# A change to a kernel

A Trainium2 kernel in raw Bass. Each change is traced through the code before it is run; then its result is given, and at the end why.

## The inputs

From the reference program:

~~~python
kernel_name = 'mk_seq_preln_d4_jaxref_r8_e7dad8'
~~~

The reference program's inputs, by name, type and shape:

~~~text
L0_attn_x: float32 [1, 2048, 128]
L0_attn_decay_logit: float32 [128]
L0_attn_W: float32 [128, 128]
L0_attn_b: float32 [128]
L0_attn_conv_w: float32 [128, 1, 5]
L0_attn_conv_b: float32 [128]
L0_ffn_gate_w: float32 [16, 128]
L0_ffn_w1: float32 [16, 128, 64]
L0_ffn_w3: float32 [16, 128, 64]
L0_ffn_w2: float32 [16, 64, 128]
L1_attn_W_qkv: float32 [128, 384]
L1_attn_ln_gamma: float32 [8]
L1_attn_ln_beta: float32 [8]
L1_attn_W_proj: float32 [128, 128]
L1_attn_b_proj: float32 [128]
L1_ffn_gate_w: float32 [16, 128]
L1_ffn_w_gate: float32 [16, 128, 64]
L1_ffn_w_up: float32 [16, 128, 64]
L1_ffn_w_down: float32 [16, 64, 128]
L1_ffn_ws_gate: float32 [128, 64]
L1_ffn_ws_up: float32 [128, 64]
L1_ffn_ws_down: float32 [64, 128]
L2_attn_W_qkva: float32 [384, 128]
L2_attn_gamma: float32 [128]
L2_ffn_Wg: float32 [128, 8]
L2_ffn_bg: float32 [8]
L2_ffn_W1: float32 [8, 128, 256]
L2_ffn_b1: float32 [8, 256]
L2_ffn_W2: float32 [8, 256, 128]
L2_ffn_b2: float32 [8, 128]
L3_attn_proj_mat: float32 [8, 128]
L3_attn_wq: float32 [128, 128]
L3_attn_bq: float32 [128]
L3_attn_wk: float32 [128, 128]
L3_attn_bk: float32 [128]
L3_attn_wv: float32 [128, 128]
L3_attn_bv: float32 [128]
L3_attn_wo: float32 [128, 128]
L3_attn_bo: float32 [128]
L3_attn_ln1_g: float32 [128]
L3_attn_ln1_b: float32 [128]
L3_attn_w1: float32 [128, 512]
L3_attn_b1: float32 [512]
L3_attn_w2: float32 [512, 128]
L3_attn_b2: float32 [128]
L3_attn_ln2_g: float32 [128]
L3_attn_ln2_b: float32 [128]
L3_ffn_W1: float32 [128, 512]
L3_ffn_b1: float32 [512]
L3_ffn_W2: float32 [512, 128]
L3_ffn_b2: float32 [128]
~~~

## The kernel

This version passes the check below. Parts that the changes do not touch are left out, as marked.

~~~python
from contextlib import ExitStack
import numpy as np
import concourse.bass as bass
from concourse import mybir
F32 = mybir.dt.float32
F32R = mybir.dt.float32r
U32 = mybir.dt.uint32
ALU = mybir.AluOpType
ACT = mybir.ActivationFunctionType
AX = mybir.AxisListType
P = 128
T = 2048
CH = 512
# ... lines 14 to 39 left out
MADE = [("wt0s", 128), ("taps", TAPS * 128), ("wqk1c", 256)]
# ... lines 41 to 103 left out
def build(nc, x_in, w_split, w_exact, w_raw, out):
    with ExitStack() as ctx:
# ... lines 106 to 112 left out
        Z = sb("Z", [P, NC * TL, P])
        PAD = TAPS // 2
        XH = sb("XH", [P, T + 2 * PAD], F32R)
        XL = sb("XL", [P, T + 2 * PAD], F32R)
# ... lines 117 to 121 left out
        XN = sb("XN", [P, TL, P])
# ... lines 123 to 140 left out
        R = bank("route_bank")
# ... lines 142 to 222 left out
        qkv_full = sem("qkv_full")
        v_copied = sem("v_copied")
        v_turned = sem("v_turned")
        v_placed = sem("v_placed")
# ... lines 227 to 232 left out
        qk_read = sem("qk_read")
# ... lines 234 to 244 left out
        al_ready = sem("al_ready")
# ... lines 246 to 282 left out
        def wh(name, a=0, n=P):
            o = SPLIT_AT[name][0] + a
            return WH[:, o:o + n], WL[:, o:o + n]
# ... lines 286 to 288 left out
        def front_dve(v, chain, n, c, pos):
            m = count(n, c)
            src = front_source(n)
# ... lines 292 to 299 left out
            if pos == 0:
# ... lines 301 to 304 left out
                read_stats(lambda j: src[:, c * TL + j, :], True)
            if pos == 1:
# ... lines 307 to 309 left out
                dst = (lambda j: Z[:, c * TL + j, :]) if n == 6 else (lambda j: XN[:, j, :])
                for j in range(TL):
                    i = nc.vector.tensor_scalar(dst(j), src[:, c * TL + j, :], mv[:, j, 0:1],
# ... lines 313 to 330 left out
            f = ROUTED.get(n)
# ... lines 332 to 335 left out
            Rv = R[:, 0:TL * E].rearrange("p (t e) -> p t e", t=TL)
# ... lines 337 to 400 left out
        def front_act(a, chain, n, c, pos):
            m = count(n, c)
            if pos == 2:
# ... lines 404 to 408 left out
                elif n in (6, 7):
# ... lines 410 to 414 left out
            f = ROUTED.get(n)
# ... lines 416 to 419 left out
            if pos == 4:
                a.wait_ge(logits_t, r + 1)
                bias = raw("bg2")[0:E, :] if n == 5 else zero[0:E, :]
                nc.scalar.activation(YL[0:E, :], R[0:E, :], ACT.Identity, bias=bias).then_inc(logits_sb, 1)
            if pos == 6:
                Rv = R[:, 0:TL * E].rearrange("p (t e) -> p t e", t=TL)
# ... lines 426 to 432 left out
            if pos == 10:
                a.wait_ge(weights_t, r + 1)
                nc.scalar.activation(SCT[0:2 * NH, bass.ds(c % 2 * CH, CH)], R[0:2 * NH, :], ACT.Copy)\
# ... lines 436 to 480 left out
        def front_pe(pe, n, c, pos):
# ... lines 482 to 492 left out
            f = ROUTED.get(n)
# ... lines 494 to 497 left out
            if pos == 4:
                pe.wait_ge(xl_ready, m + 1)
                if n == 3 and c == 0:
                    pe.wait_ge(v_placed, 2 * NC)
# ... lines 502 to 504 left out
                mm3(R[:, :], wh(f"gate{(n - 1) // 2}"), (chunk(XH, c, PAD), chunk(XL, c, PAD)), True, True)\
                    .then_inc(logits_t, 1)
            if pos == 5:
                pe.wait_ge(logits_sb, r + 1)
                for j in range(TL):
                    i = nc.tensor.transpose(R[:, j * E:(j + 1) * E], YL[0:E, j * P:(j + 1) * P],
                                            ident[0:E, 0:E])
                i.then_inc(logits_tok, 1)
            if pos == 10:
                pe.wait_ge(weights_tok, r + 1)
                for j in range(TL):
                    i = nc.tensor.transpose(R[0:2 * NH, j * P:(j + 1) * P],
                                            SC2[:, j * 2 * NH:(j + 1) * 2 * NH], ident)
                i.then_inc(weights_t, 1)
        def mm3(dst, w, x, start, stop):
            nc.tensor.matmul(dst, w[0], x[0], start=start, stop=False)
            nc.tensor.matmul(dst, w[0], x[1], start=False, stop=False)
            return nc.tensor.matmul(dst, w[1], x[0], start=False, stop=stop)
# ... lines 523 to 533 left out
        def tail_dve(v, chain, t, c):
# ... lines 535 to 539 left out
            elif t == 7:
# ... lines 541 to 552 left out
        AO = [buf[0], buf[1]]
        MO = [buf[2], buf[3]]
# ... lines 555 to 581 left out
        def hooks(f, c, b, hook, tail_late):
            if late_start(f, c, b):
                hook(LATE_NORM)
            for pos in STEPS_AT[f.blocks].get(b, ()):
# ... lines 586 to 590 left out
        def ffn_pe(pe, f, c, hook):
# ... lines 592 to 601 left out
            def up(c, b):
                n = block_no(f, c, b)
                xs = (chunk(XH, c, PAD), chunk(XL, c, PAD))
                if in_stage(f, c, b, 2):
                    pe.wait_ge(act_done, n - 1)
                mm3(G[n % 2][:, :], wh(f.up, b * P), xs, True, True).then_inc(first_full, 1)
                if f.gate:
                    if in_stage(f, c, b, 2):
                        pe.wait_ge(mul_done, n - 1)
                    mm3(U[n % 2][:, :], wh(f.gate, b * P), xs, True, True).then_inc(second_full, 1)
# ... lines 612 to 622 left out
            def down(c, b):
                n = block_no(f, c, b)
                if b == 0:
                    y_bank_free(pe, f.tail, c)
                    if f.experts == 8:
                        s = SCT[0:2 * NH, bass.ds(c % 2 * CH, CH)]
                        bh, bl = wh("b2_2")
# ... lines 630 to 632 left out
                mm3(Y[:, :], wh(f.down, b * P), (rbuf[n % 2][:, :], rbuf[2 + n % 2][:, :]),
# ... lines 634 to 643 left out
        def ffn_act(a, chain, f, c, hook):
# ... lines 645 to 663 left out
            def result(c):
                yt_free(a, f.tail, c)
                a.wait_ge(down_done, block_no(f, c, f.blocks - 1) + 1)
                bias = {"ffn3": raw("b2_3"), "ffn4": raw("fb2")}.get(f.key, zero)
# ... lines 668 to 680 left out
        def ffn_dve(v, chain, f, c, hook):
# ... lines 682 to 690 left out
            def weigh(c, b):
# ... lines 692 to 695 left out
                src = MO[n % 2] if f.gate else AO[n % 2]
                if b == f.plain_block:
                    nc.vector.tensor_copy(HO[n % 3], src).then_inc(h_ready, 1)
                else:
                    v.wait_ge(spread_full, f.spread0 + f.spread * c + b // f.spread_every + 1)
                    nc.vector.tensor_tensor(HO[n % 3], src, SP[:, :], ALU.mult).then_inc(h_ready, 1)
            def split(c, b):
                n = block_no(f, c, b)
                v.wait_ge(act_done, n + 1)
                if in_stage(f, c, b, 2):
                    v.wait_ge(down_done, n - 1)
                nc.vector.tensor_copy(rbuf[n % 2][:, :], AO[n % 2]).then_inc(hh_ready, 1)
                if not low_on_pool(f, c, b):
                    low(nc.vector, v, f, n)
            for b in range(f.blocks):
                if f.gate:
                    gate(c, b)
                    for at_ in lagged(f, c, b, 1):
                        weigh(*at_)
                elif f.dense:
                    split(c, b)
                else:
                    weigh(c, b)
                if not f.dense and (c, b) == (NC - 1, f.blocks - 1):
                    for k in (2, 1):
                        low(nc.vector, v, f, block_no(f, c, f.blocks - k))
                hooks(f, c, b, hook, 1)
        def low(e_, eng, f, n):
            eng.wait_ge(hh_ready, n + 1)
            if e_ is nc.vector and n:
                eng.wait_ge(hl_ready, n)
            e_.tensor_tensor(rbuf[2 + n % 2][:, :], AO[n % 2] if f.dense else HO[n % 3],
                             rbuf[n % 2][:, :].bitcast(F32), ALU.subtract).then_inc(hl_ready, 1)
        def low_on_pool(f, c, b):
            return c * f.blocks + b < NC * f.blocks - 2
        def ffn_pool(g, chain, f, c, hook, work):
            for b in range(f.blocks):
                for at_ in lagged(f, c, b, 0 if f.dense else 2):
                    if low_on_pool(f, *at_):
                        low(nc.gpsimd, g, f, block_no(f, *at_))
                hooks(f, c, b, hook, 0)
                if b % 3 == 2:
                    work()
        def stage0_pe(pe, c, hook):
            if c == 0:
                pe.wait_ge(made_ready, 1)
                pe.wait_ge(x32_ready, NC)
            pe.wait_ge(xl_ready, min(c + 2, NC))
            bank_, e = (Y, SP)[c % 2][:, :], c % 2
            if c >= 2:
                pe.wait_ge(yt_ready, c - 1)
            for k in range(TAPS):
                mm3(bank_, wh("taps", k * P), (chunk(XH, c, k), chunk(XL, c, k)), k == 0, False)
            pe.wait_ge(s_low, c + 1)
            mm3(bank_, wh("wt0s"), (rbuf[e][:, :], rbuf[2 + e][:, :]), False, True).then_inc(y_full, 1)
        def stage0_act(a, chain, c, hook):
            yt_free(a, 0, c)
            a.wait_ge(y_full, c + 1)
            nc.scalar.activation(YT[:, :], (Y, SP)[c % 2][:, :], ACT.Identity, bias=bias0).then_inc(yt_ready, 1)
        def stage0_dve(v, chain, c, hook):
            e = c % 2
            if hook and c < 2:
                return
            if c >= 2:
                v.wait_ge(y_full, c - 1)
            nc.vector.tensor_copy(rbuf[e][:, :], chunk(S0, c)).then_inc(s_high, 1)
            v.wait_ge(s_high, c + 1)
            nc.vector.tensor_tensor(rbuf[2 + e][:, :], chunk(S0, c), rbuf[e][:, :].bitcast(F32), ALU.subtract)\
                .then_inc(s_low, 1)
        UN = 2 * TL
        NU = NC * UN
        HU = NH // 2
        GR = 2 * NH
        QN = [S0[:, 0:CH], S0[:, CH:2 * CH]]
        KN = [S0[:, 2 * CH:3 * CH], S0[:, 3 * CH:4 * CH]]
        Zf = Z[:, :, :].rearrange("p a b -> p (a b)")
        AT = [Zf[:, 0:CH], Zf[:, CH:2 * CH]]
        qc, kc = Zf[:, 2 * CH:3 * CH], Zf[:, 3 * CH:4 * CH]
        KM = [B[:, 4 * k_:4 * k_ + 4, :].rearrange("p a b -> p (a b)").rearrange("p (h t) -> p h t", h=NH)
              for k_ in range(2)]
        PRB = [buf[8], buf[9]]
        PT = [buf[10], buf[11]]
# ... lines 778 to 787 stand in the diff
                pe.wait_ge(piece_ready, READY_AT["wv1"])
            if b != 4:
                if b < 7:
                    attn_prepare_pe(pe, 0, b if b < 4 else b - 1)
                else:
                    attn_values_pe(pe, 0, 0)
        def attn_early_act(a, b):
            if b < 4:
                attn_prepare_act(a, 0, b)
            if b == 7:
                attn_values_act(a, 0, 0)
        def attn_early_dve(v, b):
            if b == 3:
                attn_prepare_dve(v, 0, 2)
            if b == 6:
                attn_prepare_dve(v, 0, 4)
        def attn_prepare_pe(pe, c, step):
            xs = (chunk(XH, c, PAD), chunk(XL, c, PAD))
# ... lines 806 to 817 stand in the diff
                nc.tensor.matmul(R[0:GR, :], raw("mean_k"), sqk, start=True, stop=False)
                nc.tensor.matmul(R[0:GR, :], raw("mean_q"), sqq, start=False, stop=True).then_inc(var_full, 1)
            if step == 3:
                if c:
                    y_bank_free(pe, 2, c - 1)
                else:
                    pe.wait_ge(var_read, 1)
                mm3(VQ(c)[:, :], wh("wv1"), xs, True, True).then_inc(qkv_full, 1)
            if step == 4:
                if not c:
                    pe.wait_ge(v_copied, 1)
                pe.wait_ge(rstd_qk, c + 1)
                nc.tensor.matmul(R[:, :], raw("spread_k")[0:GR, :], rstd, start=True, stop=True).then_inc(rstd_full, 1)
            if step == (4 if c else 5):
                if c:
                    pe.wait_ge(v_copied, c + 1)
                else:
                    pe.wait_ge(qk_read, 1)
                nc.tensor.matmul(VQ(c)[:, :], raw("spread_q")[0:GR, :], rstd, start=True, stop=True).then_inc(rstd_full, 1)
        def attn_values_pe(pe, c, half):
            pe.wait_ge(v_copied, c + 1)
            if half == 0:
                pe.wait_ge(qk_read, 2 * c + 2)
            else:
                pe.wait_ge(v_placed, 2 * c + 1)
            for w in range(4):
                i = nc.tensor.transpose(R[:, w * P:(w + 1) * P],
                                        VTD[:, 4 * half + w, :, :].rearrange("p s t -> p (s t)"), ident)
# ... lines 846 to 852 stand in the diff
                nc.scalar.activation(sq, src[:, :], ACT.Square)
                nc.scalar.activation(dst, src[:, :], ACT.Copy).then_inc(centred, 1)
            if step == 2:
                a.wait_ge(var_full, c + 1)
                if c >= 2:
                    a.wait_ge(al_ready, c - 1)
                nc.scalar.activation(sdev, R[0:GR, :], ACT.Sqrt, bias=epsv[0:GR, :]).then_inc(var_read, 1)
            if step == 3:
                a.wait_ge(qkv_full, 3 * c + 3)
                if c:
                    a.wait_ge(v_turned, 2 * c)
                for s_ in range(2):
                    i = nc.scalar.activation(VTD[:, :, s_, :], VQ(c)[:, :].rearrange("p (w t) -> p w t", t=WIN), ACT.Copy)
                i.then_inc(v_copied, 1)
        def attn_values_act(a, c, half):
            a.wait_ge(v_turned, 2 * c + half + 1)
            if c:
                a.wait_ge(o_full, UN * (c - 1) + 4 * half + 4)
            src = R[:, :].rearrange("p (i w q h d) -> p i w q h d", i=2, w=2, q=HU, h=2)
            for s_ in range(2):
                rows = slice(64 * s_, 64 * s_ + 64)
                for i_ in range(2):
                    for w in range(2):
                        i = nc.scalar.activation(VB[rows, 2 * half + i_, :, w, s_, 0:HD],
                                                 src[rows, i_, w, :, s_, :], ACT.Copy)
            i.then_inc(v_placed, 1)
        def attn_prepare_dve(v, c, step):
            if step == 2:
                v.wait_ge(var_read, c + 1)
                nc.vector.reciprocal(rstd, sdev).then_inc(rstd_qk, 1)
            if step == 4:
                for k, (bank_, x, dst) in enumerate(((R, kc, KN), (VQ(c), qc, QN))):
                    v.wait_ge(rstd_full, 2 * c + k + 1)
                    v.wait_ge(centred, 2 * c + 2)
                    nc.vector.tensor_tensor(x, x, bank_[:, :], ALU.mult).then_inc(qk_read, 1)
                    v.wait_ge(qk_read, 2 * c + k + 1)
                    if c >= 2:
                        v.wait_ge(s_full, UN * (c - 1))
                    nc.vector.tensor_scalar(dst[c % 2], x, raw("ln_g1"), raw("ln_b1"), ALU.mult, ALU.add)\
                        .then_inc(qk_ready, 1)
        def attn_mask(eng, tile):
            c, i_ = tile // TL, tile % TL
            if tile >= NC * TL:
                return
            heads, done = {nc.vector: (range(0, 8), masked_dve), nc.gpsimd: (range(8, 12), masked_pool),
                           nc.scalar: (range(12, 16), masked_act)}[eng]
            eng.wait_ge(qk_ready, 2 * c + 1)
            if tile >= 2:
                eng.wait_ge(s_full, 2 * (tile - 2) + (1 if eng is nc.vector else 2))
            for h in heads:
                dst, src = KM[tile % 2][:, h, :], KN[c % 2][:, i_ * P:(i_ + 1) * P]
                if eng is nc.scalar:
                    i = eng.activation(dst, src, ACT.Copy, scale=raw("head_mask", h, 1))
                else:
                    i = eng.tensor_scalar(dst, src, raw("head_mask", h, 1), None, ALU.mult)
            i.then_inc(done, 1)
        def attn_pe(pe, c, hook):
            def scores(N):
                if N >= NU:
                    return
                tile, u = N // 2, N % 2
                c_, i_ = tile // TL, tile % TL
                for done in ((masked_pool, masked_act) if u else (masked_dve,)):
                    pe.wait_ge(done, tile + 1)
                if N % UN == 0:
                    pe.wait_ge(qk_ready, 2 * c_ + 2)
                if N >= 2:
                    pe.wait_ge(s_read, N - 1)
                for w in range(2):
                    tok = slice(i_ * P + w * WIN, i_ * P + (w + 1) * WIN)
                    i = nc.tensor.matmul(G[u][w * WIN:(w + 1) * WIN, :], QN[c_ % 2][:, tok],
                                         KM[tile % 2][:, HU * u:HU * u + HU, w * WIN:(w + 1) * WIN],
                                         start=True, stop=True)
                i.then_inc(s_full, 1)
            def turn(N):
                u = N % 2
                pe.wait_ge(p_ready, N + 1)
                if N >= 2:
                    pe.wait_ge(pt_ready, N - 1)
                for q in range(4):
                    i = nc.tensor.transpose(U[u][:, q * P:(q + 1) * P], PRB[u][:, q * P:(q + 1) * P], ident)
                i.then_inc(p_turned, 1)
            def weigh(N):
                tile, u = N // 2, N % 2
                pe.wait_ge(pt_ready, N + 1)
                if N % (UN // 2) == 0:
                    pe.wait_ge(v_placed, N // (UN // 2) + 1)
                if u == 0 and tile:
                    pe.wait_ge(o_read, tile)
                for q in range(4):
                    pr = 4 * u + q
                    i = nc.tensor.matmul(SP[:, pr * 36:(pr + 1) * 36], PT[u][:, q * P:(q + 1) * P],
                                         VB[:, tile % TL, pr, :, :, :].rearrange("p a b d -> p (a b d)"),
                                         start=True, stop=True)
                i.then_inc(o_full, 1)
            nxt = c + 1 < NC
            if c == 0:
                body_start(pe, 2, 0)
                scores(0)
            for n in range(UN):
                N = c * UN + n
                if n == 6 and nxt:
                    attn_prepare_pe(pe, c + 1, 4)
                if N:
                    turn(N - 1)
                scores(N + 1)
                if N >= 2:
                    weigh(N - 2)
                if n == 0:
                    attn_values_pe(pe, c, 1)
                    if c == 0:
                        hook(-1)
                if n == 3 and c:
                    attn_turn_pe(pe, c - 1)
# ... lines 967 to 974 stand in the diff
                turn(NU - 1)
                weigh(NU - 2)
                weigh(NU - 1)
                attn_turn_pe(pe, c)
                hook(10)
                attn_project_pe(pe, c)
# ... lines 981 to 987 stand in the diff
            if c + 1 < NC:
                pe.wait_ge(qk_read, 2 * c + 4)
            for j in range(TL):
                i = nc.tensor.transpose(Y[:, j * P:(j + 1) * P], AT[c % 2][:, j * P:(j + 1) * P], ident)
            i.then_inc(a_turned, 1)
        def attn_project_pe(pe, c):
            pe.wait_ge(piece_ready, READY_AT["wproj"])
            pe.wait_ge(al_ready, c + 1)
            mm3(Y[:, :], wh("wproj"), (rbuf[0][:, :], rbuf[1][:, :]), True, True).then_inc(y_full, 1)
        def attn_out_act(a, c):
            a.wait_ge(a_turned, c + 1)
            if c:
                a.wait_ge(al_ready, c)
            nc.scalar.activation(A32w, Y[:, :], ACT.Copy).then_inc(a32_ready, 1)
        def attn_project_act(a, c):
            yt_free(a, 2, c)
            a.wait_ge(y_full, count_y(2, c) + 1)
            nc.scalar.activation(YT[:, :], Y[:, :], ACT.Identity, bias=raw("bproj")).then_inc(yt_ready, 1)
        def attn_project_dve(v, c):
            v.wait_ge(a32_ready, c + 1)
            if c:
                v.wait_ge(y_full, count_y(2, c))
            nc.vector.tensor_copy(rbuf[0][:, :], A32w).then_inc(ah_ready, 1)
            v.wait_ge(ah_ready, c + 1)
            nc.vector.tensor_tensor(rbuf[1][:, :], A32w, rbuf[0][:, :].bitcast(F32), ALU.subtract)\
                .then_inc(al_ready, 1)
        def attn_act(a, chain, c, hook):
            nxt = c + 1 < NC
            def probs(N):
                a.wait_ge(s_read, N + 1)
                nc.scalar.activation(PRB[N % 2], PRB[N % 2], ACT.Exp).then_inc(p_ready, 1)
            def evac(N):
                a.wait_ge(p_turned, N + 1)
                if N >= 2:
                    a.wait_ge(o_full, N - 1)
                nc.scalar.activation(PT[N % 2], U[N % 2][:, :], ACT.Copy).then_inc(pt_ready, 1)
            if c == 0:
                body_start(a, 2, 0)
                attn_mask(nc.scalar, 0)
            for n in range(UN):
                N = c * UN + n
                probs(N)
                if N:
# ... lines 1031 to 1043 stand in the diff
                attn_values_act(a, c + 1, 0)
            else:
                evac(NU - 1)
                attn_out_act(a, c)
                hook(10)
                attn_project_act(a, c)
        def attn_dve(v, chain, c, hook):
            nxt = c + 1 < NC
            def finish(tile):
                v.wait_ge(o_full, 2 * tile + 2)
                c_, i_ = tile // TL, tile % TL
                O = SP[:, 0:HU * 36].rearrange("p (q w h d) -> p q w h d", q=HU, w=2, h=2)
                for w in range(2):
                    rows = slice(64 * w, 64 * w + 64)
                    i = nc.vector.reciprocal(orec[rows, :].rearrange("p (q h) -> p q h", h=2),
                                             O[rows, :, w, :, HD])
                chain(i)
                for w in range(2):
                    rows = slice(64 * w, 64 * w + 64)
                    for h2 in range(2):
                        i = nc.vector.tensor_tensor(
                            AT[c_ % 2][rows, i_ * P:(i_ + 1) * P].rearrange("p (q h d) -> p q h d", h=2, d=HD)[:, :, h2, :],
                            O[rows, :, w, h2, 0:HD],
                            bcast(orec[rows, :].rearrange("p (q h) -> p q h", h=2)[:, :, h2].unsqueeze(2),
                                  [64, HU, HD]), ALU.mult)
                i.then_inc(o_read, 1)
            if c == 0:
                body_start(v, 2, 0)
                attn_mask(nc.vector, 0)
            for n in range(UN):
                N = c * UN + n
                u = n % 2
                v.wait_ge(s_full, N + 1)
                Sv = G[u][:, :].rearrange("p (h k) -> p h k", k=WIN)
                chain(nc.vector.tensor_reduce(amax[:, HU * u:HU * u + HU], Sv, AX.X, ALU.max))
                if N >= 2:
                    v.wait_ge(p_turned, N - 1)
                nc.vector.tensor_tensor(PRB[u].rearrange("p (h k) -> p h k", k=WIN), Sv,
                                        bcast(amax[:, HU * u:HU * u + HU].unsqueeze(2), [P, HU, WIN]), ALU.subtract)\
# ... lines 1083 to 1096 stand in the diff
            if not nxt:
                finish(NU // 2 - 2)
                finish(NU // 2 - 1)
                attn_project_dve(v, c)
        def attn_pool(g, chain, c, hook, work):
            if c == 0:
# ... lines 1103 to 1112 stand in the diff
            if c == 0:
                body_start(eng, 4, 0)
            elif c >= 2:
                eng.wait_ge(yt_ready, count(4, c - 1))
        def scan_pe(pe, c, hook):
            scan_start(pe, c)
            xs = (chunk(XH, c, PAD), chunk(XL, c, PAD))
            pe.wait_ge(piece_ready, READY_AT["wqkva"])
            pe.wait_ge(xl_ready, count(4, c) + 1)
            for k in range(3):
                mm3(SB[c % 2][k][:, :], wh("wqkva", (2 - k) * P), xs, True, True).then_inc(scan_in, 1)
        def scan_act(a, chain, c, hook):
            scan_start(a, c)
            a.wait_ge(scan_in, 3 * c + 1)
            nc.scalar.activation(buf[c % 2], SB[c % 2][0][:, :], ACT.Sigmoid).then_inc(sig_ready, 1)
        def scan_dve(v, chain, c, hook):
            scan_start(v, c)
            v.wait_ge(sig_ready, c + 1)
            v.wait_ge(scan_in, 3 * c + 2)
            chain(nc.vector.tensor_tensor_scan(buf[2], buf[c % 2], SB[c % 2][1][:, :], 0.0 if c == 0 else carry,
                                               ALU.mult, ALU.add))
            chain(nc.vector.tensor_copy(carry, buf[2][:, CH - 1:CH]))
            v.wait_ge(scan_in, 3 * c + 3)
            yt_free(v, 4, c)
            nc.vector.tensor_tensor(YT[:, :], buf[2], SB[c % 2][2][:, :], ALU.mult).then_inc(yt_ready, 1)
        UL = 16
        UALL = 2 * NC * UL
        TB = [G[0], G[1], U[0]]
        AHEAD = len(TB)
        def PB(cp):
            return U[1] if cp else R
        TURNED = [U[1], TN]
        KVB = [SP, R]
        OB = [SP, R]
        MB = [buf[0], buf[1]]
        RB = [buf[2], buf[3]]
        AB = [buf[4], buf[5]]
        SN = [buf[6], buf[7]]
        CS = [buf[8], buf[9]]
        P32 = [buf[10], buf[11]]
        FH, FL = wh("w1_2", 0, 4 * CH)
        V4 = STG[:, 0:2, :]
        A32 = VT3 = STG[:, 2, :]
        KS = [[t_[:, k:k + CH] for t_ in wh("keys_parts", 0, 2 * CH) for k in (0, CH)],
              [FH[:, k * CH:(k + 1) * CH] for k in range(4)]]
        TURN = 2.0 * float(np.pi)
        VSTEP = 4
        def proj_no(cp, s_):
            return min(cp, NC) * 5 + max(0, cp - NC) * 4 + s_
        def lin_proj_pe(pe, cp, s_):
            c = cp % NC
            xs = (chunk(XH, c, PAD), chunk(XL, c, PAD))
            k = proj_no(cp, s_)
            if s_ == 0:
                pe.wait_ge(xl_ready, count(6, c) + 1)
            if k:
                pe.wait_ge(proj_sb, k)
            else:
                pe.wait_ge(weights_sb, FFN2.router0 + NC)
            if cp and s_ == 0:
                pe.wait_ge(v4_ready, min(cp, NC))
            if s_ == VSTEP:
                mm3(PB(cp)[:, :], wh("wv3"), xs, True, True).then_inc(proj_full, 1)
            else:
                mm3(PB(cp)[:, :], wh("wk3" if cp < NC else "wq3", s_ * P), xs, True, True).then_inc(proj_full, 1)
        def lin_turn_pe(pe, cp):
            k = proj_no(cp, VSTEP)
            pe.wait_ge(proj_sb, k + 1)
            for j in range(TL):
                i = nc.tensor.transpose(PB(cp)[:, j * P:(j + 1) * P], VT3[:, j * P:(j + 1) * P], ident)
            i.then_inc(vt_turned, 1)
        def lin_turn_act(a, cp):
            k = proj_no(cp, VSTEP)
            a.wait_ge(vt_turned, cp + 1)
            if cp >= 2:
                a.wait_ge(unit_used, UL * (cp - 1))
            nc.scalar.activation(V4[:, cp % 2, :], PB(cp)[:, :], ACT.Copy).then_inc(v4_ready, 1)
        def lin_proj_act(a, cp, s_):
            k = proj_no(cp, s_)
            a.wait_ge(proj_full, k + 1)
# ... lines 1193 to 1201 left out
        def lin_split(e_, g, cp, s_):
# ... lines 1203 to 1207 left out
            dst, lo = KS[cp % 2][s_], slice(P // 2, P)
            if cp:
                nc.gpsimd.tensor_scalar(dst, P32[s_ % 2], 1.0, 0.0, ALU.mult, ALU.add).then_inc(ks_high, 1)
            else:
                nc.vector.tensor_copy(dst, P32[s_ % 2]).then_inc(ks_high, 1)
            g.wait_ge(ks_high, 4 * cp + s_ + 1)
            e_.tensor_tensor(dst[lo, :], P32[s_ % 2][lo, :], dst[lo, :].bitcast(F32), ALU.subtract)\
# ... lines 1215 to 1232 left out
        def lin_use(pe, q):
            cp, n = q // UL, q % UL
            if cp < NC:
# ... lines 1236 to 1239 left out
                for s_, src in enumerate((CS, SN)):
# ... lines 1241 to 1244 left out
                    i = nc.tensor.matmul(KVB[s_][rows, :], V4[:, cp % 2, i_ * P + 32 * g_:i_ * P + 32 * g_ + 32],
                                         src[q % 2], start=q < 4, stop=q >= NC * UL - 4)
                i.then_inc(unit_used, 1)
            else:
# ... lines 1249 to 1255 left out
                for s_, src in enumerate((CS, SN)):
# ... lines 1257 to 1260 left out
                    i = nc.tensor.matmul(OB[c % 2][rows, :], KVT[:, s_, j, rows], src[q % 2],
# ... lines 1262 to 1330 left out
        def lin_hooks(n, hook, tail_at, steps):
            if n == tail_at:
                hook(-1)
            for pos in steps.get(n, ()):
# ... lines 1335 to 1413 left out
        def output_act(a, c):
# ... lines 1415 to 1417 left out
            else:
                a.wait_ge(al_ready, NC + c)
            nc.scalar.activation(A32[:, :], OB[c % 2][:, :], ACT.Copy).then_inc(oq_read, 1)
        def project_pe(pe, c):
            y_bank_free(pe, 6, c)
            pe.wait_ge(al_ready, NC + c + 1)
            mm3(Y[:, :], wh("wo3"), (rbuf[0][:, :], rbuf[1][:, :]), True, True).then_inc(y_full, 1)
# ... lines 1425 to 1428 left out
        def project_dve(v, c):
# ... lines 1430 to 1434 left out
            nc.vector.tensor_tensor(rbuf[1][:, :], A32[:, :], rbuf[0][:, :].bitcast(F32), ALU.subtract)\
                .then_inc(al_ready, 1)
# ... lines 1437 to 1458 left out
        def walk(which, eng, chain, do_front, do_tail):
            late = False
            for body, c, tail, norm, route in slots():
                was_late, late = late, body in ("stage0", "scan") or isinstance(body, Ffn) and body.dense
                late_norm = norm if not late else route if was_late else None
                def hook(pos):
# ... lines 1465 to 1467 left out
                    elif pos >= EARLY:
# ... lines 1469 to 1472 left out
                    elif pos == LATE_NORM:
                        do_front(body.norm, 1, 2)
                        do_front(body.norm, 1, 3)
                    elif pos == LATE_ROUTE:
# ... lines 1477 to 1499 left out
        def _(sp):
# ... lines 1501 to 1505 left out
            for i, (_, kind, _, _, col, n) in enumerate(PIECES):
                if i >= STAGES:
                    sp.wait_ge(piece_ready, i - STAGES + 1)
                src = w_split if kind == "split" else w_exact
                sp.dma_start(STG[:, i % STAGES, 0:n], src[:, col:col + n]).then_inc(piece_loaded[i % STAGES], 16)
# ... lines 1511 to 1516 left out
        def _(g):
# ... lines 1518 to 1544 left out
            for body, c, tail, norm, route in slots():
# ... lines 1546 to 1548 left out
                limit = {"stage0": 0, FFN0: 1, "attn": 2, FFN1: 2, "scan": 3, FFN2: 3}.get(body, 3)
                if isinstance(body, Ffn):
                    ffn_pool(g, chain, body, c, hook, lambda: work(limit))
                elif body in ("keys", "queries"):
                    lin_pool(g, c + (NC if body == "queries" else 0), hook)
                elif body == "attn":
# ... lines 1555 to 1708 left out
~~~

## The check

Each version is built for the chip and then run in the instruction-level simulator with its race detector on. The run must end, and the outputs must be finite and agree with the reference within bounds. A version can fail by a data race, a semaphore race, a deadlock, NaN or inf, wrong values, a read of memory that it has not written, or a refusal by the build. The simulator fills memory that was never written with NaN and refuses most reads of bytes that still belong to an earlier tile.

## Change 1, to the kernel above

~~~diff
--- before.py
+++ after.py
@@ -778,10 +778,11 @@
         WK = sb("WK", [P, 3, CH])
         sqq, sqk = WK[:, 0, :], WK[:, 1, :]
         sdev, rstd = WK[0:GR, 2, :], WK[0:GR, 0, :]
-        A32w = WK[:, 2, :]
+        A32w = WK[:, 1, :]
         VTD = KVT[:, :, :, :].rearrange("p s j m -> p (s j m)").rearrange("p (w s t) -> p w s t", s=2, t=WIN)
         def VQ(c):
             return Y if c else R
+        PREPARE_AT = {1: 0, 2: 1, 3: 2, 5: 3}
         def attn_early_pe(pe, b):
             if b == 0:
                 pe.wait_ge(made_ready, 2)
@@ -806,12 +807,14 @@
             if step == 0:
                 pe.wait_ge(xl_ready, count(2, c) + 1)
                 if c:
-                    pe.wait_ge(v_placed, 2 * c)
+                    pe.wait_ge(qk_read, 2 * c)
                 else:
                     pe.wait_ge(weights_sb, FFN0.router0 + NC)
-                mm3(R[:, :], wh("wqk1c", 0), xs, True, True).then_inc(qkv_full, 1)
+                mm3(VQ(c)[:, :], wh("wqk1c", 0), xs, True, True).then_inc(qkv_full, 1)
             if step == 1:
                 pe.wait_ge(centred, 2 * c + 1)
+                if c:
+                    pe.wait_ge(v_placed, 2 * c)
                 mm3(R[:, :], wh("wqk1c", P), xs, True, True).then_inc(qkv_full, 1)
             if step == 2:
                 pe.wait_ge(centred, 2 * c + 2)
@@ -846,7 +849,7 @@
             i.then_inc(v_turned, 1)
         def attn_prepare_act(a, c, step):
             if step in (0, 1):
-                src, sq, dst = ((R, sqq, qc), (R, sqk, kc))[step]
+                src, sq, dst = ((VQ(c), sqq, qc), (R, sqk, kc))[step]
                 a.wait_ge(qkv_full, 3 * c + 1 + step)
                 if c and step == 0:
                     a.wait_ge(qk_ready, 2 * c)
@@ -967,8 +970,8 @@
                 if n == 4 and c:
                     attn_project_pe(pe, c - 1)
                 attn_hooks(n, c, hook, 5)
-                if n in (2, 3, 4, 5) and nxt:
-                    attn_prepare_pe(pe, c + 1, n - 2)
+                if n in PREPARE_AT and nxt:
+                    attn_prepare_pe(pe, c + 1, PREPARE_AT[n])
                 if n == 7 and nxt:
                     attn_values_pe(pe, c + 1, 0)
             if not nxt:
@@ -981,7 +984,7 @@
         def attn_hooks(n, c, hook, tail_at):
             if n == tail_at and c:
                 hook(-1)
-            for pos in {2: (11, 2, 3, 4)}.get(n, (n if n < 2 else n + 2,)):
+            for pos in {0: (0,), 1: (4,), 2: (1, 5), 3: (11, 2, 6), 4: (3, 7), 5: (8,), 6: (9,)}.get(n, ()):
                 hook(pos)
         def attn_turn_pe(pe, c):
             pe.wait_ge(o_read, (c + 1) * TL)
@@ -1031,13 +1034,13 @@
                     evac(N - 1)
                 if n == 1:
                     attn_values_act(a, c, 1)
-                if n == 3 and c:
-                    attn_out_act(a, c - 1)
                 if n == 4 and c:
                     attn_project_act(a, c - 1)
                 attn_hooks(n, c, hook, 5)
-                if n in (2, 3, 4, 5) and nxt:
-                    attn_prepare_act(a, c + 1, n - 2)
+                if n in PREPARE_AT and nxt:
+                    attn_prepare_act(a, c + 1, PREPARE_AT[n])
+                if n == 3 and c:
+                    attn_out_act(a, c - 1)
                 if n % 2 == 0:
                     attn_mask(nc.scalar, c * TL + n // 2 + 1)
             if nxt:
@@ -1083,14 +1086,14 @@
                     .then_inc(s_read, 1)
                 if n == 6 and nxt:
                     attn_prepare_dve(v, c + 1, 4)
+                if n == 4 and c:
+                    attn_project_dve(v, c - 1)
                 if u == 0:
                     if N >= 4:
                         finish(N // 2 - 2)
                     attn_mask(nc.vector, N // 2 + 1)
                 if n == 0 and c == 0:
                     hook(-1)
-                if n == 3 and c:
-                    attn_project_dve(v, c - 1)
                 attn_hooks(n, c, hook, 6)
                 if n == 5 and nxt:
                     attn_prepare_dve(v, c + 1, 2)
@@ -1103,10 +1106,10 @@
                 body_start(g, 2, 0)
                 attn_mask(nc.gpsimd, 0)
             for n in range(UN):
-                attn_hooks(n, c, hook, 4)
                 if n % 2 == 0:
                     attn_mask(nc.gpsimd, c * TL + n // 2 + 1)
-                elif n > 1:
+                attn_hooks(n, c, hook, 4)
+                if n % 2 and n > 1:
                     work()
         SB = [(U[0], G[1], G[0]), (U[1], SP, Y)]
         def scan_start(eng, c):
~~~

### Trace

1. The diff, hunk by hunk.
 - `A32w` moves from `WK[:, 2, :]` to `WK[:, 1, :]`, which is `sqk`. `PREPARE_AT = {1: 0, 2: 1, 3: 2, 5: 3}` is new.
 - PE prepare step 0: the wait becomes `qk_read, 2 * c`, and the destination becomes `VQ(c)` (Y when c > 0). Step 1 gains `v_placed, 2 * c`.
 - ACT prepare step 0 reads `VQ(c)`.
 - PE attention loop: steps 0, 1, 2, 3 move from n = 2, 3, 4, 5 to n = 1, 2, 3, 5.
 - `attn_hooks`: new table of positions per n.
 - ACT loop: same step moves, and `attn_out_act(a, c - 1)` goes from before the hooks to after the prepare call at n = 3.
 - DVE loop: `attn_project_dve(v, c - 1)` moves from n = 3 to n = 4, before `finish`.
 - Pool loop: mask before hooks, and `work()` keeps its condition n odd and above 1.

2. The alias of `A32w` and `sqk`. Does the copy overwrite squares that PE still needs? PE reads `sqk` in the `mean_k` matmul, and the `mean_q` matmul after it increments `var_full`. ACT step 2 waits `var_full, c + 1`, and `attn_out_act` now follows it on ACT. The Trainium skill's TensorE page says matmuls complete in program order, so that count covers the `sqk` read. In the last body there is no prepare, and the preceding body's step 2 already waited. The write side is ordered.

3. The reverse direction: does step 1 for chunk k (in body k-1, n = 2) write `sqk` while DVE still reads the earlier `A32w`? The earlier copy is `attn_out_act(k-3)` in body k-2. In that body at n = 4, `attn_project_act(k-3)` waits for `y_full`, which PE raises after `al_ready, k-2`; DVE raises that with the subtraction that reads `A32w`. ACT is therefore past the read before it reaches body k-1. For k = 3: `attn_out_act(0)`, `al_ready` 1, project in body 1, `sqk` written in body 2. This is covered.

4. Bank Y in step 0. Body 0, n = 1, prepares chunk 1: `qk_read >= 2` is met by the two increments of chunk 0. `scores(1)` has already waited `masked_act >= 1`, which ACT raises after its body start. In body 1, step 0 of chunk 2 writes Y at n = 1 after `qk_read >= 4`, so the `spread_q` product of chunk 1 has been read. ACT's copy of Y raises `centred`; PE waits `centred, 5` in step 1 at n = 2, before `attn_turn_pe(0)` writes Y at n = 3. The new Y use is ordered by printed waits, apart from the omitted body of `y_bank_free`.

5. Now the ACT order at n = 3, with the unchanged lines of step 2:
 `if c >= 2:` / `a.wait_ge(al_ready, c - 1)` / `nc.scalar.activation(sdev, R[0:GR, :], ACT.Sqrt, ...)`.
 That wait guarded `sdev` against the old `A32w`, which shared slot 2. It is still there. What meets it now? `al_ready` is raised in attention only by `attn_project_dve`, once per chunk, so value k-1 for prepared chunk k needs `attn_project_dve(k-2)`. The count starts from zero for attention: `attn_project_pe` waits `al_ready, c + 1`, and the later linear part waits `NC + c + 1`.

6. Body c = 0 first: prepared chunk is 1, so `c >= 2` is false and no wait is made. `attn_out_act` is also skipped because `if n == 3 and c`. Body 0 gets past this place.

7. Body c = 1. T = 2048 and CH = 512 give four chunks, so `nxt` holds. ACT reaches n = 3 and runs:
 - `attn_prepare_act(a, 2, 2)`: wait `var_full >= 3`, then wait `al_ready >= 1`.
 - only after that, `attn_out_act(a, 0)`: wait `a_turned >= 1`, copy Y to `A32w`, raise `a32_ready` to 1.
 DVE at n = 4 runs `attn_project_dve(v, 0)`: `v.wait_ge(a32_ready, 1)`, copy, then the subtraction raises `al_ready` to 1.
 So ACT waits for `al_ready` 1, DVE needs `a32_ready` 1, and the only instruction giving that sits behind ACT's wait in the same stream.

8. Could another instruction give `a32_ready` or `al_ready` earlier? The other call of `attn_out_act` is `attn_out_act(a, c)` in the `else` of `if nxt`, which is the last body only. The other printed `al_ready` increment is `project_dve`, in the linear part that waits `NC + c`. Neither can come before body 1, n = 3.

9. The old order is a check on the count. There, `attn_out_act(a, 0)` ran at n = 3 before any prepare of that n, DVE projected at n = 3, and step 2 ran at n = 4. The wait for 1 was then met. The new schedule moves step 2 to n = 3, and the copy behind it, so the same constant asks for a future event.

10. Do the others stall too? PE at n = 3 in body 1 issues `attn_turn_pe(0)`, which needs `o_read >= 4`; `finish(3)` comes at N = 10, n = 2, so this passes. It then issues step 2 and `var_full` reaches 3. At n = 4 PE holds at `attn_project_pe(0)` on `al_ready >= 1` if it gets that far. DVE holds at n = 4 at the latest. Nothing remains that can release ACT.

11. The hook table: PE position 4 at n = 1 and 5 at n = 2 write R near the prepare steps. The lines that say which bodies route are left out, so sharing of R there stays open. Position 10 is absent from both the old and the new table within n = 0..7; the last body calls `hook(10)` separately.

12. Weighing: the aliasing of `A32w` and the Y bank close on `var_full`, `y_full` and `centred`. The cycle of step 7 is certain on every schedule and comes in the second attention chunk. The hook order is only a possibility. The forecast is that ACT stays at `al_ready >= 1` and the run does not end.

Verdict before the run: it deadlocks (chance of passing: 3 in 100).

### Result

The version deadlocked.

~~~text
DeadlockException: Deadlock detected!
simulate(): machine quiescent with 33 timeline(s) still parked — deadlock:
  core 0 I-110: parked on SemWait { wait: SyncWait { sync_type: semaphore, id: 109, ant_name: Some("piece_ready"), wait_mode: sem_ge_imm, wait_value: Some(25), wait_reg: None }, receive_overhead_ns: 0 }
  core 0 I-1484: parked on SemWait { wait: SyncWait { sync_type: semaphore, id: 175, ant_name: Some("al_ready"), wait_mode: sem_ge_imm, wait_value: Some(1), wait_reg: None }, receive_overhead_ns: 8 }
  core 0 I-390: parked on SemWait { wait: SyncWait { sync_type: semaphore, id: 164, ant_name: Some("qk_ready"), wait_mode: sem_ge_imm, wait_value: Some(5), wait_reg: None }, receive_overhead_ns: 8 }
  core 0 I-4343: parked on SemWait { wait: SyncWait { sync_type: semaphore, id: 173, ant_name: Some("a32_ready"), wait_mode: sem_ge_imm, wait_value: Some(1), wait_reg: None }, receive_overhead_ns: 7 }
[cut]
~~~

## Trying a fix

Steps 5 and 7 found it: `I-1484` waits for `al_ready` 1, `I-4343` for `a32_ready` 1. With `A32w` now in slot 1, the wait before `sdev` guards nothing; it must go, while `attn_out_act` must stay behind `var_full` to protect `sqk`.

~~~diff
--- before.py
+++ after.py
@@ -858,6 +858,4 @@
             if step == 2:
                 a.wait_ge(var_full, c + 1)
-                if c >= 2:
-                    a.wait_ge(al_ready, c - 1)
                 nc.scalar.activation(sdev, R[0:GR, :], ACT.Sqrt, bias=epsv[0:GR, :]).then_inc(var_read, 1)
             if step == 3:
~~~

ACT can now reach `attn_out_act`, which releases DVE and PE. Reuse of `sdev` remains ordered: the previous reciprocal raises `rstd_qk`, PE waits for it in step 4, and only later raises the next `var_full`. Slot 1 is protected by `var_full` and by the `y_full` wait of `attn_project_act`. The main remaining risk is the new hook order in left-out bodies, which the deadlock may have hidden; it weighs less than the closed cycle. Chance of passing: 85 in 100.

The patched version passed the check.

The pass confirms that the wait before `sdev` can go under this check; the patched version was not run on a chip. The patch cures the fault by deleting an obsolete wait, adding no order and giving up no overlap or part of the change. The run tested all hunks together, so the new hook order is not proven alone, and its routing lines are left out. The printed lines show no second place to mend.

## Why change 1 failed

The deciding rule, from the code, is that a wait is never met when every increment that could meet it depends on an instruction queued behind it in the same stream. Before the change the copy stood one n ahead of step 2, so the count that the wait asked for did not depend on anything behind the wait. The Trainium skill's PSUM page calls the ScalarE queue strict FIFO, so a chip would hang too (not run).

The trace in hindsight. The forecast before the change was right, by the true cause. Step 7 decided it, and step 9's comparison of the old and new order holds.

Step 10 left open whether PE reaches `attn_project_pe(0)`. By the code it does not: at N = 12, `weigh(10)` needs `o_read` 5, while `finish(4)` follows the blocked projection on DVE. The visible message does not name that wait.

Step 11 rested on left-out routing lines. The patched version keeps the same hook table, `A32w` alias and Y use, so the simulator raises no fault there; that settles nothing about a chip.

To carry over. When calls are reordered on an engine, recheck each wait that they cross or carry: whether its producer now depends on a later instruction of the same stream. When a buffer moves to another slot, also ask whether each wait that guarded the former slot still protects anything.
